# A change to a kernel

A Trainium2 kernel in raw Bass. Each change is traced through the code before it is run; then its result is given, and at the end why.

## The inputs

From the reference program:

~~~python
kernel_name = 'mk_hybrid_d1_jaxref_r8_ac2b22'
~~~

The reference program's inputs, by name, type and shape:

~~~text
L0_attn_a_x: float32 [4, 512, 128]
L0_attn_a_norm_weight: float32 [128]
L0_attn_a_w_qkv: float32 [384, 128]
L0_attn_a_temperature: float32 [8, 1, 1]
L0_attn_a_w_out: float32 [128, 128]
L0_attn_b_W_qkv: float32 [128, 384]
L0_attn_b_b_qkv: float32 [384]
L0_attn_b_W_proj: float32 [128, 128]
L0_attn_b_b_proj: float32 [128]
L0_ffn_router_w: float32 [8, 128]
L0_ffn_actor_w1: float32 [50, 128]
L0_ffn_actor_b1: float32 [50]
L0_ffn_actor_w2: float32 [6, 50]
L0_ffn_actor_b2: float32 [6]
L0_ffn_gate_w: float32 [8, 336, 128]
L0_ffn_up_w: float32 [8, 336, 128]
L0_ffn_down_w: float32 [8, 128, 336]
~~~

## The kernel

This version passes the check below. Parts that the changes do not touch are left out, as marked.

~~~python
from contextlib import ExitStack
import concourse.bass as bass
from concourse import mybir
F32 = mybir.dt.float32
F32R = mybir.dt.float32r
BF16 = mybir.dt.bfloat16
ALU = mybir.AluOpType
ACT = mybir.ActivationFunctionType
AX_X = mybir.AxisListType.X
P = 128
NB = 4
T = 512
NT = T // P
D = 128
H, DH = 8, 16
E, I, CH = 8, 336, 21
KMAX, AH = 6, 50
LN_EPS, RMS_EPS = 1e-5, 1e-6
B_SCALE = 8 ** -0.5 / 10
X10, X25, X85, X95 = (-2.1972245773362196, -1.0986122886681098, 1.7346010553881064, 2.9444389791664403)
LAG = 3
WCH = 3
WCOLS = WCH * P
NSTAGE = 6
NEG = -1e30
C_QKV, C_OUT, C_BQKV, C_BPROJ, C_ROUTER, C_ACTOR = 0, 384, 512, 896, 1024, 1032
C_ALL = C_ACTOR + P
A_STEPS = [(0, "stats"), (1, "xn"), (3, "xT"), (5, "aqk", 0), (6, "aqk", 1), (8, "av"), (9, "asim"), (10, "ass"),
           (11, "ascale"), (13, "asT"), (14, "amax"), (15, "aexp"), (16, "anorm"), (18, "aT"), (20, "aav"), (22, "y")]
B_STEPS = ([(0, "stats"), (1, "xn"), (3, "xT"), (4, "xl"), (6, "bqk", 0), (7, "bqk", 1), (7, "bqkl", 0), (8, "bqkl", 1)]
           + [(10 + 4 * i, "bs", i) for i in range(NT)]
           + [(11 + 4 * i + part, "bsp", i, part) for i in range(NT) for part in range(4)]
           + [(15, "bv"), (17, "bvl"), (27, "bexp")]
           + [(29 + j, "bpl", j) for j in range(NT)] + [(28 + j, "bpT", j) for j in range(NT)]
           + [(32, "bo", 0), (34, "bo", 1), (35, "bol"), (36, "by"), (37, "byx")])
B_EVERY = 22
A_STARTS = (-42, -30, 0, 18)
F_STEPS = [(0, "stats"), (1, "xn"), (3, "xT"), (4, "xl"), (6, "route"), (7, "rexp"), (7, "inner", 0), (8, "inner", 1),
           (9, "rsum"), (10, "rrank"), (10, "tanh"), (11, "gelu"), (13, "act"), (14, "actk"), (16, "sbc")]
SHIFTS = 2
F_AHEAD = 21
TURNS = dict(xT=1, aqk=1, av=1, asim=1, asT=1, aT=1, aav=1, y=1, route=2, act=1, sbc=1, yT=1,
             bqk=1, bv=1, bs=1, bpT=1, bo=1, by=1)
FREED_BY = dict(asim="ascale", asT="amax", act="actk", bpT="bpl", bo="bol", by="byx")
COST = dict(stats=(0, 0, 1.2), xn=(0, 0, 1.1), xT=(.4, .5, 0), xl=(0, 0, .6), aqk=(.9, 1, 0), av=(.9, .5, 0),
            asim=(1.3, 0, 0), ass=(0, 0, .1), ascale=(0, 0, .3), asT=(.1, 0, 0), amax=(0, 0, .5), aexp=(0, 3, 0),
            anorm=(0, 0, .3), aT=(.1, .2, 0), aav=(.9, .5, 0), y=(.9, 0, .6), route=(2, 1.1, .3), rexp=(0, 2.7, 0),
            rsum=(0, 0, 1.3), rrank=(0, 0, 1.1), tanh=(0, .5, 0), gelu=(0, 0, .6), act=(.9, 0, 0), actk=(0, 0, 1.9),
            sbc=(.4, .5, 0), yT=(.4, 0, .6), bqk=(.7, 1, 0), bqkl=(0, 0, .6), bs=(.7, .5, 0), bsp=(0, 0, .9),
            bv=(.7, 0, .6), bvl=(0, 0, 1), bexp=(0, 4.6, 0), bpT=(.4, .5, 0), bpl=(0, 0, .6), bo=(1.3, .3, 0),
            bol=(0, 0, .6), by=(.7, 0, 0), byx=(0, 0, 1.4))
DEBT = 1.0
def thread(kind, b, steps, start):
    norm = ("stats", "xn", "xT", "xl")
    return [start, [(s[0], (s[1], kind, b) if s[1] in norm else (s[1], b) + s[2:])
                    for s in sorted(steps, key=lambda v: v[0])], 0]
def needs(s):
    kind, b = s[0], s[-1] if s[0] in ("stats", "xn", "xT", "xl") else s[1]
    prev = b - 1
    if kind == "stats":
        return {"A": [], "F": [("y", b) if b < NB else ("byx", b - NB)], "B": [("yT", b)]}[s[1]]
    if kind == "xT" and s[1] == "A":
        return [("av", prev)]
    if kind in ("xT", "xl") and s[1] == "B":
        return [("bv", prev)]
    return {"aqk": [("asim", prev)], "av": [("aav", prev)], "aexp": [("aT", prev)], "ascale": [("asT", prev), ("amax", prev)],
            "ass": [("ascale", prev)], "aT": [("aav", prev)], "aav": [("y", prev)], "amax": [("aexp", prev)],
            "bqk": [("bs", prev, NT - 1)], "bs": [("bpT", prev, NT - 1)], "bvl": [("bo", prev, 1)],
            "bv": [("bvl", prev)], "bpT": [("bo", prev, 1)], "bexp": [("byx", prev)], "bo": [("by", prev)],
            "route": [("act", prev)], "rsum": [("actk", prev)], "actk": [("sbc", prev)]}.get(kind, [])
def plan():
    last = CH * 2 * NB
    threads = [thread("F", n, F_STEPS, CH * n - F_AHEAD) for n in range(2 * NB)]
    threads += [[CH * (n + 1) + 3, [(0, ("yT", n))], 0] for n in range(2 * NB - 1)]
    threads += [thread("B", b, B_STEPS, CH + 3 + B_EVERY * b) for b in range(NB)]
    threads += [thread("A", b, A_STEPS, A_STARTS[b]) for b in range(NB)]
    pieces = [("wp", j) for j in range(3 * CH // WCH)]
    steps, done, order = [], set(), {}
    free_after = []
    debt = [0.0, 0.0]
    def ready(s):
# ... lines 82 to 92 left out
        return all(len(free_after) + i < 3 or free_after[len(free_after) + i - 3] in done for i in range(n))
    def add(s):
        steps.append(s)
        done.add(s)
        if s[0] == "stats":
            order[s[1:]] = len(order)
        if s[0] in TURNS and not (s[0] == "bo" and s[2]):
            by = s
            if s[0] == "xT" and s[1] != "A":
                by = ("xl",) + s[1:]
            if s[0] in FREED_BY:
                by = (FREED_BY[s[0]],) + (s[1:2] if s[0] == "bo" else s[1:])
            free_after.extend([by] * TURNS[s[0]])
    for k in range(A_STARTS[0], last):
        if k >= 0:
            if k % CH == 0:
                assert ("sbc", k // CH) in done, k
            add(("gu", k))
            if k >= LAG:
                add(("down", k - LAG))
            if k:
                add(("hl", k - 1))
        if pieces and (k >= 0 or k >= A_STARTS[0] + 5 and len(pieces) > 3 * CH // WCH - NSTAGE):
            add(pieces.pop(0))
        pe = 1.9
        act, dve = debt[0] + 1.0, debt[1] + 1.2
        for th in threads:
            while th[1] and th[0] + th[1][0][0] <= k:
                s = th[1][0][1]
                cost = COST.get(s[0], (0, 0, 0))
                late = k >= 0 and th[2] < SHIFTS and (act + cost[1] > pe + cost[0] + DEBT + (cost[1] > 2) * 3 or dve + cost[2] > pe + cost[0] + DEBT)
                if not ready(s) or late:
                    th[0] += 1
                    th[2] += 1
                    break
                th[1].pop(0)
                add(s)
                pe, act, dve = pe + cost[0], act + cost[1], dve + cost[2]
        debt = [max(0.0, act - pe), max(0.0, dve - pe)]
    assert not any(th[1] for th in threads)
    for s in [("hl", last - 1), *[("down", k) for k in range(last - LAG, last)], ("yT", 2 * NB - 1)]:
        add(s)
    return steps, order
def build(nc, x_d, small_d, gate_d, up_d, down_d, w2_d, cols_d, rows_d, out_d):
    steps, norm_no = plan()
    turn_of = {}
    turns = 0
# ... lines 140 to 148 left out
    with ExitStack() as ctx:
        base = (nc.sbuf_base + 63) // 64 * 64
        cursor = [base]
        def sb(name, shape, dt=F32):
            size = 1
            for n in shape[1:]:
                size *= n
            size = (size * (2 if dt == BF16 else 4) + 31) // 32 * 32
            t = nc.alloc_sbuf_tensor_at(name, shape, dt, offset=cursor[0])
            cursor[0] += size
            return t
        X = sb("X", [P, NB * NT, D])
# ... lines 161 to 163 left out
        raw = sb("raw", [P, C_ALL])
        SWh, SWl = (sb(n, [P, C_ALL - C_BQKV], F32R) for n in ("SWh", "SWl"))
        ident = sb("ident", [P, P])
        w2 = sb("w2", [AH, KMAX + 2])
        cols = sb("cols", [P, 6])
# ... lines 169 to 194 left out
        YT = sb("YT", [P, T])
        sbc = [sb(f"sbc{i}", [P, T]) for i in range(2)]
# ... lines 197 to 204 left out
        oA = sb("oA", [P, T])
        ss, rs = (sb(n, [P, 2]) for n in ("ss", "rs"))
        simT, sim, attn, attnT = (sb(n, [P, P]) for n in ("simT", "sim", "attn", "attnT"))
        qn, amx, ars, ari = (sb(n, [P, 1]) for n in ("qn", "amx", "ars", "ari"))
# ... lines 209 to 216 left out
        Sb = sb("Sb", [P, NT, T])
# ... lines 218 to 220 left out
        bmx = sb("bmx", [P, NT])
        brs = sb("brs", [P, NT])
# ... lines 223 to 226 left out
        bank = [ctx.enter_context(nc.psum_tensor(f"bank{i}", [P, 512], F32)) for i in range(8)]
        OACC = bank[7]
        def sem(name):
            return ctx.enter_context(nc.semaphore(name))
        x_loaded = [sem(f"x_loaded{b}") for b in range(NB)]
        small_loaded = sem("small_loaded")
# ... lines 233 to 236 left out
        dve_did = sem("dve_did")
        etemp_ready = sem("etemp_ready")
        bq_ready = sem("bq_ready")
        wn_ready = sem("wn_ready")
        swh_ready, swl_ready = sem("swh_ready"), sem("swl_ready")
        wh_ready, wl_dve, wl_pool = sem("wh_ready"), sem("wl_dve"), sem("wl_pool")
        stats_ready, rstd_ready, xn_ready, xh_ready = (sem(n) for n in ("stats_ready", "rstd_ready", "xn_ready", "xh_ready"))
        m_full = [sem(f"m_full{i}") for i in range(3)]
        m_free = [sem(f"m_free{i}") for i in range(3)]
        sums_ready, norms_ready, simT_ready, simx_ready, aexp_done, attn_ready = (
            sem(n) for n in ("sums_ready", "norms_ready", "simT_ready", "simx_ready", "aexp_done", "attn_ready"))
        exp8_ready, factor_ready, inner_ready, th_ready, g_ready, sx_ready = (
            sem(n) for n in ("exp8_ready", "factor_ready", "inner_ready", "th_ready", "g_ready", "sx_ready"))
        pr_ready = sem("pr_ready")
        pe_sub = sem("pe_sub")
        g_full, silu_done, u_full, t2_done, a_done = (sem(n) for n in ("g_full", "silu_done", "u_full", "t2_done", "a_done"))
        ahi_done, alo_done, down_done, y_free = (sem(n) for n in ("ahi_done", "alo_done", "down_done", "y_free"))
        qf_ready, qh_ready, qkl_ready, v_ready = (sem(n) for n in ("qf_ready", "qh_ready", "qkl_ready", "v_ready"))
        sp_ready, bexp_done = sem("sp_ready"), sem("bexp_done")
        pth_ready, oth_ready = sem("pth_ready"), sem("oth_ready")
        mk_ready = sem("mk_ready")
        stored = sem("stored")
        def m_bank(t):
            return bank[4 + t % 3]
        def wait_full(eng, t):
            eng.wait_ge(m_full[t % 3], t // 3 + 1)
        def wait_free(eng, t):
            eng.wait_ge(m_free[t % 3], t // 3 + 1)
        def n_free(t):
            return m_free[t % 3]
        def piece_of(j):
            hi, lo = ((WGh, WGl), (WUh, WUl), (WDh, WDl))[j % 3]
            at = slice(j // 3 * WCOLS, j // 3 * WCOLS + WCOLS)
            return (w[:, :, :].rearrange("p c n -> p (c n)")[:, at] for w in (hi, lo))
        block = ctx.enter_context(nc.Block())
        @block.sync
        def _(sp):
            xv = x_d.rearrange("b (i p) c -> p b i c", p=P)
            sp.dma_start(X[:, 0:NT, :], xv[:, 0]).then_inc(x_loaded[0], 16)
            sp.dma_start(raw[:, :], small_d).then_inc(small_loaded, 16)
            sp.dma_start(cols[:, :], cols_d).then_inc(small_loaded, 16)
            sp.dma_start(X[:, NT:2 * NT, :], xv[:, 1]).then_inc(x_loaded[1], 16)
            sp.dma_start(rows[:, :], rows_d.partition_broadcast(P)).then_inc(rows_loaded, 16)
            sp.dma_start(w2[:, 0:KMAX], w2_d).then_inc(small_loaded, 16)
            for s in steps:
                if s[0] == "wp":
                    j = s[1]
                    if j >= NSTAGE:
                        i = j - NSTAGE
                        sp.wait_ge(wl_pool if i % 3 == 2 else wl_dve, i // 3 + 1 if i % 3 == 2 else i // 3 * 2 + i % 3 + 1)
                    at = j // 3 * WCOLS
                    sp.dma_start(stage[j % NSTAGE][:, :], (gate_d, up_d, down_d)[j % 3][:, at:at + WCOLS])\
# ... lines 289 to 292 left out
            for b in range(NB):
                wait_free(sp, turn_of["yT", NB + b])
                sp.dma_start(out_d.rearrange("b (i p) c -> p b i c", p=P)[:, b], X[:, NT * b:NT * b + NT, :])\
                  .then_inc(stored, 16)
            sp.wait_ge(stored, 16 * NB)
        @block.gpsimd
        def _(pool):
            did = [0]
            def chain(ins):
                did[0] += 1
                ins.then_inc(pool_did, 1)
                pool.wait_ge(pool_did, did[0])
            def head_mask():
                for e in range(H):
                    own = hmask[:, e * DH:e * DH + DH]
                    chain(pool.memset(own, 0.0))
                    chain(pool.affine_select(out=own, in_=own, compare_op=ALU.is_ge, fill=NEG, base=-e * DH,
                                             pattern=[[0, DH]], channel_multiplier=1))
                    r = pool.affine_select(out=own, in_=own, compare_op=ALU.is_ge, fill=NEG, base=e * DH + DH - 1,
                                           pattern=[[0, DH]], channel_multiplier=-1)
                r.then_inc(consts_ready, 1)
# ... lines 314 to 318 left out
            for s in steps:
                kind = s[0]
                if kind == "stats":
                    _, what, b = s
                    seq = norm_no[what, b]
                    if seq == 0:
                        pool.wait_ge(consts_ready, 1)
                    pool.wait_ge(stats_ready, seq + 1)
                    mv, rt, rstd = mvs[seq % 2], rts[seq % 2], rstds[seq % 2]
                    if seq >= 2:
                        pool.wait_ge(xn_ready, seq - 1)
                    by, more = (1.0 + RMS_EPS, RMS_EPS * LN_EPS) if what == "A" else (1.0, LN_EPS)
                    chain(pool.tensor_scalar(rt[:, :], mv[:, :, 1], by, more, ALU.mult, ALU.add))
# ... lines 332 to 334 left out
                if kind == "ass":
                    b = s[1]
                    pool.wait_ge(sums_ready, b + 1)
                    if b:
                        wait_free(pool, turn_of["asT", b - 1])
                    pool.tensor_tensor(rs[:, :], ss[:, :], nhalf[:, 0:2], ALU.pow).then_inc(norms_ready, 1)
                if kind == "wp" and s[1] % 3 == 2:
                    j = s[1]
                    pool.wait_ge(wh_ready, j + 1)
                    hi, lo = piece_of(j)
                    pool.tensor_tensor(lo, stage[j % NSTAGE][:, :], hi.bitcast(F32), ALU.subtract).then_inc(wl_pool, 1)
                if kind == "inner" and s[2] == 0:
                    wait_free(pool, turn_of["route", s[1]] + 1)
                    pool.tensor_scalar(hq[:, :], hq[:, :], 0.044715, 1.0, ALU.mult, ALU.add).then_inc(factor_ready, 1)
                if kind == "inner" and s[2] == 1:
                    pool.wait_ge(factor_ready, s[1] + 1)
                    pool.tensor_tensor(hq[:, :], hq[:, :], xa[:, :], ALU.mult).then_inc(inner_ready, 1)
                if kind == "gu":
                    k = s[1]
                    pool.wait_ge(t2_done, k + 1)
                    pool.wait_ge(silu_done, k + 1)
                    pool.tensor_tensor(t2[k % 3][:, :], t2[k % 3][:, :], sl[k % 2][:, :], ALU.mult).then_inc(a_done, 1)
        @block.scalar
        def _(act):
            act.wait_ge(small_loaded, 48)
            act.activation(etemp[:, :], cols[:, 5:6], ACT.Exp).then_inc(etemp_ready, 1)
            act.activation(SWh[:, :], raw[:, C_BQKV:C_ALL], ACT.Copy).then_inc(swh_ready, 1)
            act.activation(bq[:, :], cols[:, 1:2], ACT.Copy, scale=B_SCALE).then_inc(bq_ready, 1)
            for s in steps:
                kind = s[0]
                if kind == "xT":
# ... lines 366 to 368 left out
                    if what == "A":
                        if b:
                            wait_full(act, turn_of["av", b - 1])
                        act.activation(xaT[:, :], m_bank(t)[:, :], ACT.Copy).then_inc(n_free(t), 1)
                        continue
                    if what == "F" and b >= 2:
                        act.wait_ge(u_full, CH * (b - 1))
                    if what == "B" and b:
                        wait_full(act, turn_of["bv", b - 1])
                    dst = xhF[b % 2] if what == "F" else xhS
                    act.activation(dst[:, :], m_bank(t)[:, :], ACT.Copy).then_inc(xh_ready, 1)
                if kind == "aqk":
                    _, b, j = s
# ... lines 382 to 386 left out
                    act.activation(sq[:, 2 * j:2 * j + 2, :, :], tiles, ACT.Square)
                    act.activation(qk[:, 2 * j:2 * j + 2, :, :], tiles, ACT.Copy).then_inc(n_free(t), 1)
                if kind == "av":
                    b = s[1]
                    t = turn_of[s]
                    wait_full(act, t)
                    if b:
                        wait_full(act, turn_of["aav", b - 1])
                    act.activation(vT[:, :], m_bank(t)[:, :], ACT.Copy).then_inc(n_free(t), 1)
                if kind == "aexp":
                    b = s[1]
                    act.wait_ge(simx_ready, b + 1)
                    if b:
                        wait_full(act, turn_of["aT", b - 1])
                    act.activation(attn[:, :], sim[:, :], ACT.Exp, bias=amx[:, 0:1], accum_out=ars[:, 0:1])\
                       .then_inc(aexp_done, 1)
                if kind == "aT":
                    b = s[1]
                    t = turn_of[s]
                    wait_full(act, t)
                    act.activation(attnT[:, :], m_bank(t)[:, 0:P], ACT.Copy).then_inc(n_free(t), 1)
                if kind == "aav":
                    b = s[1]
                    t = turn_of[s]
                    wait_full(act, t)
                    if b:
                        wait_full(act, turn_of["y", b - 1])
                    act.activation(oA[:, :], m_bank(t)[:, :], ACT.Copy).then_inc(n_free(t), 1)
                if kind == "wp":
                    j = s[1]
                    act.wait_ge(stage_loaded[j % NSTAGE], 16 * (j // NSTAGE + 1))
                    hi, _lo = piece_of(j)
                    act.activation(hi, stage[j % NSTAGE][:, :], ACT.Copy).then_inc(wh_ready, 1)
                if kind == "rexp":
                    act.wait_ge(pe_sub, s[1] + 1)
                    act.activation(pe_[:, :, :], pe_[:, :, :], ACT.Exp).then_inc(exp8_ready, 1)
                if kind == "route":
                    n = s[1]
# ... lines 425 to 429 left out
                    act.activation(hq[:, :], m_bank(t + 1)[0:AH, :], ACT.Square, bias=cols[0:AH, 4:5])\
                       .then_inc(n_free(t + 1), 1)
                if kind == "tanh":
                    n = s[1]
                    act.wait_ge(inner_ready, n + 1)
                    act.activation(hq[:, :], hq[:, :], ACT.Tanh, scale=0.7978845608028654).then_inc(th_ready, 1)
                if kind == "sbc":
                    n = s[1]
                    t = turn_of[s]
                    wait_full(act, t)
                    if n >= 2:
                        act.wait_ge(t2_done, CH * (n - 1))
                    act.activation(sbc[n % 2][:, :], m_bank(t)[:, :], ACT.Copy).then_inc(n_free(t), 1)
                if kind == "gu":
                    k = s[1]
# ... lines 445 to 448 left out
                if kind == "hl":
                    k = s[1]
                    act.wait_ge(a_done, k + 1)
                    if k >= 2:
                        act.wait_ge(down_done, k - 1)
                    act.activation(ah[k % 2][:, :], t2[k % 3][:, :], ACT.Copy).then_inc(ahi_done, 1)
                if kind == "down" and s[1] % CH == CH - 1:
                    n = s[1] // CH
                    act.wait_ge(down_done, CH * (n + 1))
                    if n:
                        wait_full(act, turn_of["yT", n - 1])
                    act.activation(YT[:, :], OACC[:, :], ACT.Copy).then_inc(y_free, 1)
                if kind == "bqk":
                    _, b, j = s
# ... lines 463 to 473 left out
                    else:
                        act.activation(full[:, :], m_bank(t)[:, :], ACT.Identity, bias=cols[:, 2:3]).then_inc(qf_ready, 1)
                    act.wait_ge(qf_ready, 2 * b + j + 1)
                    act.activation(hi[:, :], full[:, :], ACT.Copy).then_inc(n_free(t), 1)
                if kind == "bs":
                    _, b, i = s
                    t = turn_of[s]
                    wait_full(act, t)
                    if b:
                        wait_full(act, turn_of["bpT", b - 1, NT - 1])
                    act.activation(Sb[:, i, :], m_bank(t)[:, :], ACT.Copy).then_inc(n_free(t), 1)
                if kind == "bexp":
                    b = s[1]
                    for i in range(NT):
                        act.wait_ge(sp_ready, NT * b + i + 1)
                        act.activation(Sb[:, i, :], Sb[:, i, :], ACT.Exp, bias=bmx[:, i:i + 1],
                                       accum_out=brs[:, i:i + 1]).then_inc(bexp_done, 1)
                if kind == "bpT":
                    _, b, j = s
                    t = turn_of[s]
                    wait_full(act, t)
                    if b:
                        wait_full(act, turn_of["bo", b - 1, 0])
                    act.activation(PTh[:, j, :], m_bank(t)[:, :], ACT.Copy).then_inc(pth_ready, 1)
                if kind == "bo" and s[2] == 1:
                    b = s[1]
                    t = turn_of["bo", b, 0]
                    wait_full(act, t)
                    if b:
                        wait_full(act, turn_of["by", b - 1])
                    act.activation(oTh[:, :], m_bank(t)[:, :], ACT.Copy).then_inc(oth_ready, 1)
        @block.vector
        def _(dve):
            did = [0]
            def chain(ins):
                did[0] += 1
                ins.then_inc(dve_did, 1)
                dve.wait_ge(dve_did, did[0])
# ... lines 512 to 518 left out
            for s in steps:
                kind = s[0]
                if kind == "stats":
# ... lines 522 to 529 left out
                    mv = mvs[seq % 2]
                    if seq:
                        dve.wait_ge(stats_ready, seq)
                    for i in range(NT):
                        r = dve.bn_stats(bst[:, i, :], X[:, NT * q + i, :])
                    chain(r)
                    for i in range(NT):
                        r = dve.bn_aggr(mv[:, i, :], bst[:, i, :])
                    r.then_inc(stats_ready, 1)
                    if seq == 0:
                        dve.wait_ge(small_loaded, 48)
                        dve.tensor_scalar(raw[:, 0:384], raw[:, 0:384], cols[:, 0:1], None, ALU.mult).then_inc(wn_ready, 1)
                        dve.wait_ge(wn_ready, 1)
                        dve.wait_ge(swh_ready, 1)
                        dve.tensor_tensor(SWl[:, :], raw[:, C_BQKV:C_ALL], SWh[:, :].bitcast(F32), ALU.subtract)\
                           .then_inc(swl_ready, 1)
                if kind == "xn":
                    _, what, b = s
                    q = b % NB
                    seq = norm_no[what, b]
                    mv, rstd, xn = mvs[seq % 2], rstds[seq % 2], xns[seq % 2]
                    if seq >= 2:
                        wait_full(dve, xT_turn[seq - 2])
                    dve.wait_ge(rstd_ready, seq + 1)
                    for i in range(NT):
                        r = dve.tensor_scalar(xn[:, i, :], X[:, NT * q + i, :], mv[:, i, 0:1], rstd[:, i:i + 1],
                                              ALU.subtract, ALU.mult)
                    r.then_inc(xn_ready, 1)
                if kind == "xl":
                    _, what, b = s
                    t = turn_of["xT", what, b]
                    dst, hi = (xlF[b % 2], xhF[b % 2]) if what == "F" else (xlS, xhS)
                    dve.wait_ge(xh_ready, split_no[what, b] + 1)
                    if what == "B" and b:
                        wait_full(dve, turn_of["bv", b - 1])
                    dve.tensor_tensor(dst[:, :], m_bank(t)[:, :], hi[:, :].bitcast(F32), ALU.subtract).then_inc(n_free(t), 1)
                if kind == "wp" and s[1] % 3 != 2:
                    j = s[1]
                    dve.wait_ge(wh_ready, j + 1)
                    hi, lo = piece_of(j)
                    dve.tensor_tensor(lo, stage[j % NSTAGE][:, :], hi.bitcast(F32), ALU.subtract).then_inc(wl_dve, 1)
                if kind == "ass":
                    b = s[1]
                    t = turn_of["asim", b]
                    wait_full(dve, t)
                    if b:
                        dve.wait_ge(norms_ready, b)
                    dve.tensor_scalar(ss[:, :], m_bank(t)[:, P:P + 2], 1e-24, None, ALU.max).then_inc(sums_ready, 1)
                if kind == "ascale":
                    b = s[1]
                    t = turn_of["asim", b]
                    dve.wait_ge(norms_ready, b + 1)
                    if b == 0:
                        dve.wait_ge(etemp_ready, 1)
                    dve.tensor_tensor(qn[:, :], rs[:, 1:2], etemp[:, 0:1], ALU.mult)
                    dve.tensor_scalar(simT[:, :], m_bank(t)[:, 0:P], rs[:, 0:1], None, ALU.mult).then_inc(n_free(t), 1)
                if kind == "amax":
                    b = s[1]
                    t = turn_of["asT", b]
                    if b == 0:
                        dve.wait_ge(consts_ready, 2)
                    else:
                        dve.wait_ge(aexp_done, b)
                    wait_full(dve, t)
                    dve.scalar_tensor_tensor(sim[:, :], m_bank(t)[:, 0:P], qn[:, 0:1], hmask[:, :], ALU.mult, ALU.add)\
                       .then_inc(n_free(t), 1)
                    wait_free(dve, t)
                    dve.tensor_reduce(amx[:, 0:1], sim[:, :], AX_X, ALU.max, negate=True).then_inc(simx_ready, 1)
                if kind == "anorm":
                    b = s[1]
                    dve.wait_ge(aexp_done, b + 1)
                    chain(dve.reciprocal(ari[:, :], ars[:, :]))
                    dve.tensor_scalar(attn[:, :], attn[:, :], ari[:, 0:1], None, ALU.mult).then_inc(attn_ready, 1)
                if kind in ("y", "yT"):
                    t = turn_of[s]
                    q = s[1] % NB
                    wait_full(dve, t)
                    xs = X[:, NT * q:NT * q + NT, :].rearrange("p i d -> p (i d)")
                    dve.tensor_tensor(xs, m_bank(t)[:, :], xs, ALU.add).then_inc(n_free(t), 1)
                if kind == "route":
                    n = s[1]
                    t = turn_of[s]
# ... lines 612 to 614 left out
                    dve.tensor_tensor(pe_[:, :, :], lg, p4[:, 0].unsqueeze(2).to_broadcast([P, NT, E]),
                                      ALU.subtract).then_inc(pe_sub, 1)
                    dve.wait_ge(pe_sub, n + 1)
                    dve.tensor_copy(p4[:, 5], p4[:, 0]).then_inc(n_free(t), 1)
                if kind == "rsum":
                    n = s[1]
# ... lines 621 to 635 left out
                if kind == "gelu":
                    n = s[1]
                    dve.wait_ge(th_ready, n + 1)
                    dve.scalar_tensor_tensor(hq[:, :], hq[:, :], 1.0, xa[:, :], ALU.add, ALU.mult).then_inc(g_ready, 1)
                if kind == "actk":
                    n = s[1]
# ... lines 642 to 646 left out
                    dve.scalar_tensor_tensor(al_[:, :, :], lg, 0.5,
                                             rows[:, 256:262].unsqueeze(1).to_broadcast([P, NT, KMAX]),
                                             ALU.mult, ALU.add).then_inc(n_free(t), 1)
                    wait_free(dve, t)
                    chain(dve.tensor_scalar(al_[:, :, :], al_[:, :, :], 30.0, -30.0, ALU.min, ALU.max))
                    chain(dve.tensor_reduce(p4[:, 3], al_[:, :, :], AX_X, ALU.max))
                    chain(dve.tensor_tensor(av_[:, :, :], al_[:, :, :], p4[:, 3].unsqueeze(2).to_broadcast([P, NT, KMAX]), ALU.is_ge))
                    chain(dve.scalar_tensor_tensor(av_[:, :, :], av_[:, :, :], -16.0, kidx[:, :, :], ALU.mult, ALU.add))
                    chain(dve.tensor_reduce(p4[:, 4], av_[:, :, :], AX_X, ALU.min))
                    chain(dve.scalar_tensor_tensor(rk[:, :, :], rk[:, :, :], -16.0,
                                                   p4[:, 4].unsqueeze(2).to_broadcast([P, NT, E]), ALU.add, ALU.is_lt))
                    if n:
                        wait_full(dve, turn_of["sbc", n - 1])
                    dve.tensor_tensor(sx[:, :, :, :], rk[:, :, :].unsqueeze(3).to_broadcast([P, NT, E, P // E]),
                                      pr[:, :, :].unsqueeze(3).to_broadcast([P, NT, E, P // E]), ALU.mult).then_inc(sx_ready, 1)
                if kind == "gu":
                    k = s[1]
                    if k % CH == 0:
                        wait_free(dve, turn_of["sbc", k // CH])
                    dve.wait_ge(u_full, k + 1)
                    if k >= 3:
                        dve.wait_ge(alo_done, k - 2)
                    dve.tensor_tensor(t2[k % 3][:, :], bank[2 + k % 2][:, :], sbc[k // CH % 2][:, :],
                                      ALU.mult).then_inc(t2_done, 1)
                if kind == "hl":
                    k = s[1]
# ... lines 673 to 675 left out
                    dve.tensor_tensor(alo[k % 2][:, :], t2[k % 3][:, :], ah[k % 2][:, :].bitcast(F32),
                                      ALU.subtract).then_inc(alo_done, 1)
                if kind == "bqkl":
                    _, b, j = s
                    wait_free(dve, turn_of["bqk", b, j])
                    full, hi, lo = ((qF, qh, ql), (kF, kh, kl))[j]
                    dve.tensor_tensor(lo[:, :], full[:, :], hi[:, :].bitcast(F32), ALU.subtract).then_inc(qkl_ready, 1)
                if kind == "bv":
                    b = s[1]
                    t = turn_of[s]
                    wait_full(dve, t)
                    dve.tensor_tensor(vF[:, :, :], m_bank(t)[:, :].rearrange("p (i d) -> p i d", d=D),
                                      rows[:, 0:P].unsqueeze(1).to_broadcast([P, NT, D]), ALU.add).then_inc(n_free(t), 1)
                if kind == "bvl":
                    b = s[1]
                    wait_free(dve, turn_of["bv", b])
                    if b:
                        wait_full(dve, turn_of["bo", b - 1, 0])
                    chain(dve.tensor_copy(vh[:, :, :], vF[:, :, :]))
                    dve.tensor_tensor(vl[:, :, :], vF[:, :, :], vh[:, :, :].bitcast(F32), ALU.subtract).then_inc(v_ready, 1)
                if kind == "bsp":
                    _, b, i, part = s
                    x_ = Sb[:, i, :]
                    step_no = 3 * (NT * b + i)
                    if part == 0:
                        wait_free(dve, turn_of["bs", b, i])
                        dve.tensor_scalar(mk[0][:, :], x_, X10 / 10, 2.0, ALU.is_ge, ALU.mult)
                        chain(dve.tensor_scalar(mk[1][:, :], x_, X25 / 10, 7.0, ALU.is_ge, ALU.mult))
                        dve.tensor_tensor(mk[0][:, :], mk[0][:, :], mk[1][:, :], ALU.add).then_inc(mk_ready, 1)
                    if part == 1:
                        dve.tensor_scalar(mk[2][:, :], x_, X85 / 10, 5.0, ALU.is_gt, ALU.mult)
                        chain(dve.tensor_scalar(mk[3][:, :], x_, X95 / 10, 5.0, ALU.is_gt, ALU.mult))
                        dve.tensor_tensor(mk[2][:, :], mk[2][:, :], mk[3][:, :], ALU.add).then_inc(mk_ready, 1)
                    if part == 2:
                        dve.wait_ge(mk_ready, step_no + 2)
                        chain(dve.tensor_tensor(mk[0][:, :], mk[0][:, :], mk[2][:, :], ALU.add))
                        dve.scalar_tensor_tensor(x_, mk[0][:, :], 1.0, x_, ALU.add, ALU.mult).then_inc(mk_ready, 1)
                    if part == 3:
                        dve.wait_ge(mk_ready, step_no + 3)
                        dve.tensor_reduce(bmx[:, i:i + 1], x_, AX_X, ALU.max, negate=True).then_inc(sp_ready, 1)
                if kind == "bpl":
                    _, b, j = s
                    t = turn_of["bpT", b, j]
                    dve.wait_ge(pth_ready, NT * b + j + 1)
                    if b:
                        wait_full(dve, turn_of["bo", b - 1, 0])
                    dve.tensor_tensor(PTl[:, j, :], m_bank(t)[:, :], PTh[:, j, :].bitcast(F32), ALU.subtract).then_inc(n_free(t), 1)
                    if j == 0:
                        dve.reciprocal(bri[:, :], brs[:, :])
                if kind == "bol":
                    b = s[1]
                    t = turn_of["bo", b, 0]
                    dve.wait_ge(oth_ready, b + 1)
                    dve.tensor_tensor(oTl[:, :], m_bank(t)[:, :], oTh[:, :].bitcast(F32), ALU.subtract).then_inc(n_free(t), 1)
                if kind == "byx":
                    b = s[1]
# ... lines 732 to 737 left out
                    xs = X[:, NT * b:NT * b + NT, :]
                    dve.tensor_tensor(xs, xs, bt[:, :, :], ALU.add).then_inc(n_free(t), 1)
        @block.tensor
        def _(pe):
            def turn(t):
                if t >= 3:
                    wait_free(pe, t - 3)
                return m_bank(t)
            def three(out, lh, ll, rh, rl, start=True, stop=True):
                pe.matmul(out, lh, rh, start=start, stop=False)
                pe.matmul(out, lh, rl, start=False, stop=False)
                return pe.matmul(out, ll, rh, start=False, stop=stop)
            def swide(c, n):
                return SWh[:, c - C_BQKV:c - C_BQKV + n], SWl[:, c - C_BQKV:c - C_BQKV + n]
            pe.wait_ge(consts_ready, 1)
            for s in steps:
# ... lines 754 to 763 left out
                if kind == "aqk":
                    _, b, j = s
                    t = turn_of[s]
                    if b == 0:
                        pe.wait_ge(wn_ready, 1)
                    wait_free(pe, turn_of["xT", "A", b])
                    m = turn(t)
# ... lines 771 to 791 left out
                    r.then_inc(m_full[t % 3], 1)
                if kind == "asT":
                    b = s[1]
                    t = turn_of[s]
                    wait_free(pe, turn_of["asim", b])
                    pe.transpose(turn(t)[:, 0:P], simT[:, :], ident[:, :]).then_inc(m_full[t % 3], 1)
                if kind == "aT":
                    b = s[1]
                    t = turn_of[s]
                    pe.wait_ge(attn_ready, b + 1)
                    pe.transpose(turn(t)[:, 0:P], attn[:, :], ident[:, :]).then_inc(m_full[t % 3], 1)
                if kind == "aav":
                    b = s[1]
                    t = turn_of[s]
                    wait_free(pe, turn_of["aT", b])
                    pe.matmul(turn(t)[:, :], attnT[:, :], vT[:, :], start=True, stop=True).then_inc(m_full[t % 3], 1)
                if kind == "y":
                    b = s[1]
                    t = turn_of[s]
                    wait_free(pe, turn_of["aav", b])
                    m = turn(t)
                    for i in range(NT):
# ... lines 814 to 816 left out
                if kind == "route":
                    n = s[1]
                    t = turn_of[s]
                    if n == 0:
                        pe.wait_ge(swl_ready, 1)
                    wait_free(pe, turn_of["xT", "F", n])
                    xh, xl = xhF[n % 2], xlF[n % 2]
# ... lines 824 to 931 left out
def kernel(L0_attn_a_x, L0_attn_a_norm_weight, L0_attn_a_w_qkv, L0_attn_a_temperature, L0_attn_a_w_out,
# ... lines 933 to 955 left out
    def hidden_cols(w):
        return np.ascontiguousarray(a(w).reshape(E, CH, 16, D).transpose(3, 1, 0, 2).reshape(D, CH * P))
# ... lines 958 to 968 left out
    args = [nc.dram_tensor(f"in_{n}", v.shape, F32, kind="ExternalInput").ap() for n, v in arrays.items()]
    args.append(nc.dram_tensor("out", arrays["x"].shape, F32, kind="ExternalOutput").ap())
# ... lines 971 to 974 left out
~~~

## The check

Each version is built for the chip and then run in the instruction-level simulator with its race detector on. The run must end, and the outputs must be finite and agree with the reference within bounds. A version can fail by a data race, a semaphore race, a deadlock, NaN or inf, wrong values, a read of memory that it has not written, or a refusal by the build. The simulator fills memory that was never written with NaN and refuses most reads of bytes that still belong to an earlier tile.

## Change 1, to the kernel above

~~~diff
--- before.py
+++ after.py
@@ -26,25 +26,26 @@
 C_QKV, C_OUT, C_BQKV, C_BPROJ, C_ROUTER, C_ACTOR = 0, 384, 512, 896, 1024, 1032
 C_ALL = C_ACTOR + P
 A_STEPS = [(0, "stats"), (1, "xn"), (3, "xT"), (5, "aqk", 0), (6, "aqk", 1), (8, "av"), (9, "asim"), (10, "ass"),
-           (11, "ascale"), (13, "asT"), (14, "amax"), (15, "aexp"), (16, "anorm"), (18, "aT"), (20, "aav"), (22, "y")]
+           (11, "ascale"), (13, "asT"), (14, "amax"), (15, "aexp"), (17, "aT"), (19, "aav"), (21, "y")]
 B_STEPS = ([(0, "stats"), (1, "xn"), (3, "xT"), (4, "xl"), (6, "bqk", 0), (7, "bqk", 1), (7, "bqkl", 0), (8, "bqkl", 1)]
            + [(10 + 4 * i, "bs", i) for i in range(NT)]
            + [(11 + 4 * i + part, "bsp", i, part) for i in range(NT) for part in range(4)]
            + [(15, "bv"), (17, "bvl"), (27, "bexp")]
-           + [(29 + j, "bpl", j) for j in range(NT)] + [(28 + j, "bpT", j) for j in range(NT)]
-           + [(32, "bo", 0), (34, "bo", 1), (35, "bol"), (36, "by"), (37, "byx")])
-B_EVERY = 22
+           + [(30 + j, "bpl", j) for j in range(NT)] + [(29 + j, "bpT", j) for j in range(NT)]
+           + [(32, "bo", 0), (34, "bo", 1), (35, "bol"), (37, "by"), (38, "byx")])
+B_EVERY = 23
 A_STARTS = (-42, -30, 0, 18)
 F_STEPS = [(0, "stats"), (1, "xn"), (3, "xT"), (4, "xl"), (6, "route"), (7, "rexp"), (7, "inner", 0), (8, "inner", 1),
            (9, "rsum"), (10, "rrank"), (10, "tanh"), (11, "gelu"), (13, "act"), (14, "actk"), (16, "sbc")]
-SHIFTS = 2
+GU_AFTER = {("tanh", 0): 0, ("act", 0): 1}
+SHIFTS = 1
 F_AHEAD = 21
 TURNS = dict(xT=1, aqk=1, av=1, asim=1, asT=1, aT=1, aav=1, y=1, route=2, act=1, sbc=1, yT=1,
              bqk=1, bv=1, bs=1, bpT=1, bo=1, by=1)
 FREED_BY = dict(asim="ascale", asT="amax", act="actk", bpT="bpl", bo="bol", by="byx")
 COST = dict(stats=(0, 0, 1.2), xn=(0, 0, 1.1), xT=(.4, .5, 0), xl=(0, 0, .6), aqk=(.9, 1, 0), av=(.9, .5, 0),
             asim=(1.3, 0, 0), ass=(0, 0, .1), ascale=(0, 0, .3), asT=(.1, 0, 0), amax=(0, 0, .5), aexp=(0, 3, 0),
-            anorm=(0, 0, .3), aT=(.1, .2, 0), aav=(.9, .5, 0), y=(.9, 0, .6), route=(2, 1.1, .3), rexp=(0, 2.7, 0),
+            aT=(.1, .2, .1), aav=(.9, .5, 0), y=(.9, 0, .6), route=(2, 1.1, .3), rexp=(0, 2.7, 0),
             rsum=(0, 0, 1.3), rrank=(0, 0, 1.1), tanh=(0, .5, 0), gelu=(0, 0, .6), act=(.9, 0, 0), actk=(0, 0, 1.9),
             sbc=(.4, .5, 0), yT=(.4, 0, .6), bqk=(.7, 1, 0), bqkl=(0, 0, .6), bs=(.7, .5, 0), bsp=(0, 0, .9),
             bv=(.7, 0, .6), bvl=(0, 0, 1), bexp=(0, 4.6, 0), bpT=(.4, .5, 0), bpl=(0, 0, .6), bo=(1.3, .3, 0),
@@ -103,11 +104,17 @@
             if s[0] in FREED_BY:
                 by = (FREED_BY[s[0]],) + (s[1:2] if s[0] == "bo" else s[1:])
             free_after.extend([by] * TURNS[s[0]])
-    for k in range(A_STARTS[0], last):
-        if k >= 0:
-            if k % CH == 0:
-                assert ("sbc", k // CH) in done, k
-            add(("gu", k))
+    k = A_STARTS[0] - 1
+    while k < last - 1:
+        if k + 1 < 0 or (k + 1) % CH or ("sbc", (k + 1) // CH) in done:
+            k += 1
+        else:
+            for th in threads:
+                th[0] -= 1
+        if k >= 0 and ("um", k) not in done:
+            if k >= 2:
+                add(("gu", k))
+            add(("um", k))
             if k >= LAG:
                 add(("down", k - LAG))
             if k:
@@ -127,6 +134,8 @@
                     break
                 th[1].pop(0)
                 add(s)
+                if s in GU_AFTER:
+                    add(("gu", GU_AFTER[s]))
                 pe, act, dve = pe + cost[0], act + cost[1], dve + cost[2]
         debt = [max(0.0, act - pe), max(0.0, dve - pe)]
     assert not any(th[1] for th in threads)
@@ -243,8 +252,8 @@
         stats_ready, rstd_ready, xn_ready, xh_ready = (sem(n) for n in ("stats_ready", "rstd_ready", "xn_ready", "xh_ready"))
         m_full = [sem(f"m_full{i}") for i in range(3)]
         m_free = [sem(f"m_free{i}") for i in range(3)]
-        sums_ready, norms_ready, simT_ready, simx_ready, aexp_done, attn_ready = (
-            sem(n) for n in ("sums_ready", "norms_ready", "simT_ready", "simx_ready", "aexp_done", "attn_ready"))
+        sums_ready, norms_ready, simT_ready, simx_ready, aexp_done, ari_ready = (
+            sem(n) for n in ("sums_ready", "norms_ready", "simT_ready", "simx_ready", "aexp_done", "ari_ready"))
         exp8_ready, factor_ready, inner_ready, th_ready, g_ready, sx_ready = (
             sem(n) for n in ("exp8_ready", "factor_ready", "inner_ready", "th_ready", "g_ready", "sx_ready"))
         pr_ready = sem("pr_ready")
@@ -349,7 +358,7 @@
                 if kind == "inner" and s[2] == 1:
                     pool.wait_ge(factor_ready, s[1] + 1)
                     pool.tensor_tensor(hq[:, :], hq[:, :], xa[:, :], ALU.mult).then_inc(inner_ready, 1)
-                if kind == "gu":
+                if kind == "um":
                     k = s[1]
                     pool.wait_ge(t2_done, k + 1)
                     pool.wait_ge(silu_done, k + 1)
@@ -411,7 +420,8 @@
                     wait_full(act, t)
                     if b:
                         wait_full(act, turn_of["y", b - 1])
-                    act.activation(oA[:, :], m_bank(t)[:, :], ACT.Copy).then_inc(n_free(t), 1)
+                    act.wait_ge(ari_ready, b + 1)
+                    act.activation(oA[:, :], m_bank(t)[:, :], ACT.Copy, scale=ari[:, 0:1]).then_inc(n_free(t), 1)
                 if kind == "wp":
                     j = s[1]
                     act.wait_ge(stage_loaded[j % NSTAGE], 16 * (j // NSTAGE + 1))
@@ -536,13 +546,6 @@
                     for i in range(NT):
                         r = dve.bn_aggr(mv[:, i, :], bst[:, i, :])
                     r.then_inc(stats_ready, 1)
-                    if seq == 0:
-                        dve.wait_ge(small_loaded, 48)
-                        dve.tensor_scalar(raw[:, 0:384], raw[:, 0:384], cols[:, 0:1], None, ALU.mult).then_inc(wn_ready, 1)
-                        dve.wait_ge(wn_ready, 1)
-                        dve.wait_ge(swh_ready, 1)
-                        dve.tensor_tensor(SWl[:, :], raw[:, C_BQKV:C_ALL], SWh[:, :].bitcast(F32), ALU.subtract)\
-                           .then_inc(swl_ready, 1)
                 if kind == "xn":
                     _, what, b = s
                     q = b % NB
@@ -555,6 +558,13 @@
                         r = dve.tensor_scalar(xn[:, i, :], X[:, NT * q + i, :], mv[:, i, 0:1], rstd[:, i:i + 1],
                                               ALU.subtract, ALU.mult)
                     r.then_inc(xn_ready, 1)
+                    if seq == 0:
+                        dve.wait_ge(small_loaded, 48)
+                        dve.tensor_scalar(raw[:, 0:384], raw[:, 0:384], cols[:, 0:1], None, ALU.mult).then_inc(wn_ready, 1)
+                        dve.wait_ge(wn_ready, 1)
+                        dve.wait_ge(swh_ready, 1)
+                        dve.tensor_tensor(SWl[:, :], raw[:, C_BQKV:C_ALL], SWh[:, :].bitcast(F32), ALU.subtract)\
+                           .then_inc(swl_ready, 1)
                 if kind == "xl":
                     _, what, b = s
                     t = turn_of["xT", what, b]
@@ -595,11 +605,12 @@
                        .then_inc(n_free(t), 1)
                     wait_free(dve, t)
                     dve.tensor_reduce(amx[:, 0:1], sim[:, :], AX_X, ALU.max, negate=True).then_inc(simx_ready, 1)
-                if kind == "anorm":
+                if kind == "aT":
                     b = s[1]
                     dve.wait_ge(aexp_done, b + 1)
-                    chain(dve.reciprocal(ari[:, :], ars[:, :]))
-                    dve.tensor_scalar(attn[:, :], attn[:, :], ari[:, 0:1], None, ALU.mult).then_inc(attn_ready, 1)
+                    if b:
+                        wait_free(dve, turn_of["aav", b - 1])
+                    dve.reciprocal(ari[:, :], ars[:, :]).then_inc(ari_ready, 1)
                 if kind in ("y", "yT"):
                     t = turn_of[s]
                     q = s[1] % NB
@@ -659,7 +670,7 @@
                         wait_full(dve, turn_of["sbc", n - 1])
                     dve.tensor_tensor(sx[:, :, :, :], rk[:, :, :].unsqueeze(3).to_broadcast([P, NT, E, P // E]),
                                       pr[:, :, :].unsqueeze(3).to_broadcast([P, NT, E, P // E]), ALU.mult).then_inc(sx_ready, 1)
-                if kind == "gu":
+                if kind == "um":
                     k = s[1]
                     if k % CH == 0:
                         wait_free(dve, turn_of["sbc", k // CH])
@@ -798,7 +809,7 @@
                 if kind == "aT":
                     b = s[1]
                     t = turn_of[s]
-                    pe.wait_ge(attn_ready, b + 1)
+                    pe.wait_ge(aexp_done, b + 1)
                     pe.transpose(turn(t)[:, 0:P], attn[:, :], ident[:, :]).then_inc(m_full[t % 3], 1)
                 if kind == "aav":
                     b = s[1]
~~~

### Trace

1. Hunks in order.
   - `A_STEPS` drops `anorm`; aT, aav and y move one earlier. B's late steps move, `B_EVERY` is 23, `SHIFTS` is 1, and `GU_AFTER` is added.
   - `COST` drops anorm.
   - The plan loop becomes a `while` that can stall. "gu" is split into "gu" and "um".
   - gu 0 is added after `("tanh", 0)` and gu 1 after `("act", 0)`.
   - `attn_ready` becomes `ari_ready`.
   - Pool's multiply moves to "um".
   - ACT scales oA by `ari`.
   - The raw/SWl block moves from stats to xn.
   - DVE writes `ari` at "aT".
   - DVE's t2 multiply moves to "um".
   - PE aT waits on `aexp_done`.

2. Normalisation algebra. attn has one softmax row per partition, since `accum_out=ars[:, 0:1]` sums along free. aav is `matmul(..., attnT, vT)` = attnT.T @ vT = attn @ vT, so output partition p is attn row p. Scaling that row by `ari[p]` equals scaling attn row p first. Unnormalised attn is exp(x − max), at most 1, and masked entries give 0. ars is at least about 1, so the reciprocal is finite. The values agree.

3. Is the new operand legal? `activation(..., ACT.Copy, scale=ari[:, 0:1])` is a [128,1] fp32 SBUF pointer scale with a PSUM input. The Trainium skill's ScalarE page gives scale as an immediate or a per-partition pointer, with SBUF or PSUM operands, whichever table is read. It is legal.

4. ari, first write to first read. DVE at aT b waits `aexp_done, b + 1`, then increments `ari_ready` on the reciprocal. ACT at aav b waits `ari_ready, b + 1`. For b=0 these are 1 and 1. For b=3 both are 4. Overwrite: reciprocal b=1 waits `wait_free(dve, turn_of["aav", 0])`, the increment of the very ACT copy that read ari. In the plan, `"aT": [("aav", prev)]` puts that copy earlier, so the wait cannot face a later step.

5. ars overwrite. Could aexp b write ars while reciprocal b−1 still reads it? The old path through `attn_ready` is gone: ACT's `wait_full(act, turn_of["aT", b - 1])` now shows only the PE read of attn. However, `"av": [("aav", prev)]` places aav b−1 before av b, which precedes aexp b in its thread. On ACT, aav b−1 has executed `act.wait_ge(ari_ready, b)`, which is reciprocal b−1's completion. The read is ordered before the overwrite.

6. attn itself. PE reads it after `aexp_done, b + 1`, incremented by the Exp that writes it. The next Exp waits for m_full of aT b−1, the transpose's own increment. DVE no longer touches attn. attnT's two accesses keep their old waits, and oA still waits on y b−1. Removed `attn_ready` has no waiter left in the printed lines. The dropped `chain` uses a counter, so `dve_did` values stay consistent.

7. Moved DVE block. At seq 0 it now follows the xn loop. PE aqk 0 waits `wn_ready, 1`, and aqk comes at offset 5 against xn at 1, so no waiter precedes it in step order. route 0 waits `swl_ready`, far later. The block's waits on other engines, `small_loaded` and `swh_ready`, come from SP and from ACT's preamble. Neither depends on xn.

8. Early gu. Is its data there? F 0 starts at −21: xl is nominally at −17, tanh at −11, act at −8. Six pieces are added from k=−37 to −32. Pieces 0 and 1 hold gate and up columns 0..383, which is chunks 0..2, so gu 0 and gu 1 are covered. They use u banks 2 and 3, first read at um 0 and um 1. gu 2 would need bank 2 back from um 0, added two iterations earlier. PE's and ACT's gu bodies are left out (824–931, 445–448), and the diff does not alter them. Wherever they wait on u or silu of k−2, that step is earlier in order.

9. um on DVE and Pool. `wait_free(dve, turn_of["sbc", k // CH])` follows the new guard `("sbc", (k + 1) // CH) in done`. Pool um waits `t2_done` and `silu_done` k+1; gu k precedes um k for every k. For k≥2 the order gu, um, down, hl matches the old one. `t2[k % 3]` still waits `alo_done, k - 2`, from hl k−3, added at iteration k−2. At um 3 that wants 1, from hl 0, added at k=1.

10. The loop ends. k starts at −43, the first trip sets −42, and the last sets 167 (`last - 1`). Stall trips skip gu/um/down/hl through `("um", k) not in done`, so nothing is added twice. SP's staging wait refers to piece j−6.

11. Does a stall upset the threads? B 3 starts at 21+3+69=93, so byx is at 131. F 7 nominally starts at 126 but its stats need `("byx", 3)`; F threads are scanned before B, so about 132, and sbc 7 about 148. The trip to k=147 therefore stalls about twice at k=146, lowering every `th[0]` by 2. yT 6 started at 150 and now falls due about 148, while `("down", 146)`, chunk 6's last, is added at k=149. If yT 6 were added at 148, it would precede that down step.

12. Is that admitted? PE's yT would then want YT, which ACT copies only after `down_done, CH * (n + 1)`: a wait on later steps, hence a hang. `needs` has no yT entry. Whether `ready` tests down for yT lies in lines 82 to 92, left out, as is PE's yT body. The printed lines do not show a failure; if `ready` has the test, the thread shifts to 149 and the order is right.

13. Other threads in that stall: none of the remaining A or B steps gain a dependency on chunk progress, and F 7's sbc waits `t2_done, CH * 6` = 126, already covered by um up to 146.

14. Weighing. The riskiest new access is the ACT read of `ari` with the ars reuse behind it. It is closed by `act.wait_ge(ari_ready, b + 1)`, by the `wait_free` on aav b−1, and by `av` needing aav prev. The remaining doubt is yT under a stall, resting on unseen lines; if it failed, it would be a deadlock. The forecast is a pass.

Verdict before the run: it passes the check (chance of passing: 76 in 100).

### Result

The version deadlocked.

~~~text
DeadlockException: Deadlock detected!
simulate(): machine quiescent with 6 timeline(s) still parked — deadlock:
  Core 0: ACT waits for PE, PE waits for ACT.
  Core 0: ACT is stuck at I-2256 (EventSemaphore, just before kernel.py:458): g_full (Sem147) is 148 and must be >= 149. PE I-7254 (Matmult, kernel.py:760) would add 1, but comes 7 instructions after I-7246, where PE is stuck; 19 more instructions would add to it.
  Core 0: PE is stuck at I-7246 (EventSemaphore, just before kernel.py:890): y_free (Sem155) is 6 and must be >= 7. ACT I-2266 (Activation, kernel.py:470) would add 1, but comes 7 instructions after I-2256, where ACT is stuck; 1 more instruction would add to it.
  Core 0: PL is stuck at I-870 (EventSemaphore, just before kernel.py:365): t2_done (Sem150) is 148 and must be >= 149. DVE I-4399 (TensorTensor, kernel.py:680) would add 1, but comes 2 instructions after I-4396, where DVE is stuck; 19 more instructions would add to it.
  Core 0: SP is stuck at I-203 (DMACopy, kernel.py:304): m_free0 (Sem130) is 46 and must be >= 47. DVE I-4396 (TensorTensor, kernel.py:619) would add 1, but DVE is stuck at it.
  Core 0: DVE is stuck at I-4396 (TensorTensor, kernel.py:619): m_full0 (Sem127) is 46 and must be >= 47. PE I-7250 (Matmult, kernel.py:890) would add 1, but comes 4 instructions after I-7246, where PE is stuck.
~~~

## Trying a fix

Steps 11 and 12 found this. PE waits in yT 6 for `y_free` 7, which ACT adds only in step ("down", 146). ACT is before it, in gu 148, needing `g_full` 149 from behind PE's wait. So yT 6 came before gu 148: the stall lowered `th[0]` by at least 3. `needs` must name the down step.

~~~diff
--- before.py
+++ after.py
@@ -69,5 +69,6 @@
             "bqk": [("bs", prev, NT - 1)], "bs": [("bpT", prev, NT - 1)], "bvl": [("bo", prev, 1)],
             "bv": [("bvl", prev)], "bpT": [("bo", prev, 1)], "bexp": [("byx", prev)], "bo": [("by", prev)],
-            "route": [("act", prev)], "rsum": [("actk", prev)], "actk": [("sbc", prev)]}.get(kind, [])
+            "route": [("act", prev)], "rsum": [("actk", prev)], "actk": [("sbc", prev)],
+            "yT": [("down", CH * b + CH - 1)]}.get(kind, [])
 def plan():
     last = CH * 2 * NB
~~~

For yT 6 the entry is ("down", 146), added at k = 149 before the threads are scanned, so yT 6 follows it and ACT can reach its copy. The stalling sbc 7 does not need yT 6, so the plan still ends. F's xT and sbc also wait on chunk counts, but their starts leave ample room. The risk is that `ready`, left out, likely but not certainly applies `needs` to yT, and that a tail never yet run hides another fault. Chance of passing: 87 in 100.

The patched version passed the check.

The run confirms the order: with down 146 required, the plan completes and the simulated kernel passes; it was not run on a chip. That `ready` applies `needs` to yT was a guess at left-out lines, which the pass bears out. The patch cures the fault and gives up no part of the change. The forecast's "ample room" is thin for F's xT: its start CH·n − 18 lies four trips past the gu step it needs, CH·n − 22, and `needs` names no gu.

## Why change 1 failed

A step in which an engine waits for a count must come after the step that adds it, unless the adding engine can reach that step without the waiter. In the failing version `.get(kind, [])` gives yT an empty list, and the stall branch runs `th[0] -= 1` on threads that have not started too.

Before the change, `for k in range` never stalled and starts only moved later. A chip would hang too (not run): the code's waits form a cycle, and the Trainium skill's page on debugging hangs names unsatisfiable waits as a cause.

The trace in hindsight. Step 11 found the mechanism and step 12 let it go. It says "The printed lines do not show a failure", yet it also notes that `needs` has no yT entry, so the start number was the only printed protection. The trace left open that `ready` might test down separately and forecast a pass.

Step 11's own estimate of two stalls was enough: down 146 is added before the threads at k = 149, so due 149 is safe and 148 already fails. The real shift was larger, three or more in all, at this chunk start or earlier ones. Step 14 then ranked the ari read as the riskiest access, though it is closed, above an ordering with no printed guard. The message does not contradict the ari, ars and attn steps, and the patched version passes with those lines unchanged.

To carry over. When a planner's clock gains a stall that shifts thread starts, check every step whose order rested only on its start number, here yT against down, for an explicit entry in the dependency table, and count how many stalls its margin allows.
